# A change to a kernel

A Trainium2 kernel in raw Bass. Each change is traced through the code before it is run; then its result is given, and at the end why.

## The inputs

The reference program's inputs, by name, type and shape:

~~~text
L0_attn_hidden_states: float32 [4, 1024, 256]
L0_attn_Wqa: float32 [256, 192]
L0_attn_Wqb: float32 [192, 2048]
L0_attn_Wkva: float32 [256, 128]
L0_attn_Wkvb: float32 [64, 3072]
L0_attn_Wo: float32 [2048, 256]
L0_ffn_gate_w: float32 [16, 256]
L0_ffn_w_gate_up: float32 [16, 256, 352]
L0_ffn_w_down: float32 [16, 176, 256]
L0_ffn_shared_gate_up: float32 [256, 704]
L0_ffn_shared_down: float32 [352, 256]
~~~

## The kernel

This version passes the check below. Parts that the changes do not touch are left out, as marked.

~~~python
from collections import namedtuple
from contextlib import ExitStack
import numpy as np
import concourse.bass as bass
from concourse import mybir
ALU = mybir.AluOpType
ACT = mybir.ActivationFunctionType
AX_X = mybir.AxisListType.X
F32, F16, BF16 = mybir.dt.float32, mybir.dt.float16, mybir.dt.bfloat16
I32, U32 = mybir.dt.int32, mybir.dt.uint32
ds = bass.ds
P = 128
B, S, D = 4, 1024, 256
# ... lines 14 to 17 left out
NT = B * TB
KD = D // P
NQ = H * HD
E, I_E, TOPK = 16, 176, 2
# ... lines 22 to 24 left out
LIST = NT * P + P
DUMMY = E * LIST
NMT = (NT * P * TOPK) // P + E
ROW = 2 * D + 2
# ... lines 29 to 41 left out
class Tile:
    def __init__(self, off, b=None):
        self.off, self.b = off, b
        self.i = off % TB
    def at(self, k):
        return Tile(self.off + k, self.b)
    def count(self, per, k):
        return per * self.off + k if self.b is None else self.b * (per * TB) + (per * self.off + k)
    def pair(self, per):
        n = per * (self.off // 2 + 1)
        return n if self.b is None else self.b * (per * TB // 2) + n
# ... lines 53 to 56 left out
    def row(self):
        return P * self.off if self.b is None else self.b * (P * TB) + P * self.off
    def exists(self):
        return self.b is not None or 0 <= self.off < NT
class Steps:
    def __init__(self, eng, sem, per, first):
        self.eng, self.sem, self.per, self.first, self.n = eng, sem, per, first, 0
    def do(self, ins, after_wait=None):
        self.n += 1
        assert self.n <= self.per
        ins.then_inc(self.sem, 1)
        self.eng.wait_ge(self.sem, self.first(self.per, self.n))
        if after_wait is not None:
            after_wait(self.eng)
PEEL = 4
def sections(eng, emit):
    for off in range(PEEL):
        emit(Tile(off))
    with eng.Fori(0, B - 1) as b:
        for off in range(PEEL, PEEL + TB):
            emit(Tile(off, b))
    for off in range((B - 1) * TB + PEEL, NT + 2):
        emit(Tile(off))
def build(nc, x, wqaT, wqb_peT, wqb_nopeT, wkva, wkT, wvT, wo, gateT, wgu, wd, wsg, wsd,
# ... lines 81 to 83 left out
    with ctx:
        def sb(name, shape, dt):
            return ctx.enter_context(nc.sbuf_tensor(name, shape, dt))
        def sem(name):
            return ctx.enter_context(nc.semaphore(name))
        lists = nc.dram_tensor("lists", [DUMMY + P, ROW], F16, kind="Internal").ap()
# ... lines 90 to 97 left out
        tri16 = sb("tri16", [P, P], F16)
        ones16 = sb("ones16", [P, P], F16)
        iota_e_sb = sb("iota_e_sb", [P, E], F32)
        iota_k_sb = sb("iota_k_sb", [P, E, NT], F32)
        iota_n_sb = sb("iota_n_sb", [1, NMT], F32)
        shapes = [(2, KD, NQ + 2 * C), (2, H // 2, D), (2, KD, 2 * SI), (2, 3, D)]
# ... lines 104 to 109 left out
        wr_sb = sb("wr_sb", [P, 2, KD, E], F16)
        wgu_sb = sb("wgu_sb", [P, KD, E, 2, 2 * I_E], F16)
# ... lines 112 to 117 left out
        f_att, f_natt, f_out, f_sgh, f_sd, f_guh, f_ed = (fac[:, k:k + 1] for k in range(7))
        amax_kv = sb("amax_kv", [P, KD], F32)
# ... lines 120 to 128 left out
        xT = sb("xT", [P, 2, 2, KD, P], F16)
# ... lines 130 to 148 left out
        x1 = sb("x1", [P, 2, D], F32)
        xs2 = sb("xs2", [P, 2, TOPK, ROW], F16)
        x2T = sb("x2T", [P, 2, KD, P], F16)
# ... lines 152 to 154 left out
        hT = sb("hT", [P, 2, 3, P], F16)
        den = sb("den", [P, 2, D], F32)
# ... lines 157 to 163 left out
        picked = sb("picked", [P, 2, E], F16)
        place = sb("place", [P, E], F32)
# ... lines 166 to 168 left out
        used = sb("used", [P, E], F32)
# ... lines 170 to 172 left out
        o_ps = ctx.enter_context(nc.psum_tensor("o_ps", [P, 2, 512], F32))
        tt = [t_ps[:, g, :].bitcast(F16) for g in range(2)]
        st = [s_ps[:, g, :].bitcast(F16) for g in range(4)]
        ot = [o_ps[:, g, :].bitcast(F16) for g in range(2)]
        o_flat = o_ps[:, :, :].rearrange("p a n -> p (a n)")
        names = """c_in w_k w_a w_o w_b c_ready qb_made qb_copied wq_made wq_copied wo_made wo_copied prep
# ... lines 179 to 181 left out
                   o_evs o_ready hi_o lo_o oT_made oT_act oT_dve proj_made x1_done ln2_done x2T_made x2T_ready
                   gu_made lgt_made gate_done hids hid_done hi_h lo_h route_s mask_ready rank_made slot_s slot_done
                   hT_made hT_ready down_made dense_done listed
                   used_ready pads tail_s tab_ready searched gu_amax gu_red gu_scale split
# ... lines 186 to 192 left out
        stored = [sem(f"stored{k}") for k in range(2)]
# ... lines 194 to 202 left out
        r_wqaT, at = cut(ga, 0, 2, D)
        r_pe, at = cut(ga, at, 2, H * ROPE)
        r_nopeT, at = cut(ga, at, H, QL)
        r_wkT, at = cut(ga, at, H, C)
        r_qb, at = cut(ga, at, 2, H * C)
        r_wvT, at = cut(ga, at, H, C)
        r_wsd, at = cut(ga, at, 3, D)
        r_wo, at = cut(gb, 0, H, D)
        r_out, at = cut(gb, at, H // 2, D)
        r_wsg, at = cut(gb, at, KD, 2 * SI)
        r_wr, at = cut(gb, at, KD, E)
        r_wq = work[:, 0:KD * (NQ + 2 * C)].rearrange("p (k n) -> p k n", k=KD)
        QLB = QL - P
        SPLITS = [
# ... lines 217 to 221 left out
            (r_wr, wr_sb[:, 0], wr_sb[:, 1], P, A_R),
        ]
        wgu_v = wgu.rearrange("e (k p) j -> p k e j", k=KD)
        wd_v = wd.rearrange("e (k p) n -> p k e n", p=KE)
        gu_raw = ga.rearrange("p (k e j) -> p k e j", k=KD, e=E)
        d_raw = gb.rearrange("p (k e j) -> p k e j", k=2, e=E)
        gu_w, d_w = work[:, 2 * NPE:2 * NPE + 2 * I_E], work[:, 2 * NPE + 2 * I_E:2 * NPE + 2 * I_E + D]
        SPLIT_STEPS = 3 * KD
# ... lines 230 to 232 left out
        CHUNKS = [(wgu_v[:, k, e:e + E_GU], P, N_GU) for k in range(KD) for e in range(0, E, E_GU)]
        CHUNKS += [(wd_v[:, k, e:e + E_D], KE, N_D) for k in range(2) for e in range(0, E, E_D)]
        XB, YB = 8, 4
# ... lines 236 to 244 left out
        xg, w_at = carve(work, 0, (XB, ROW), F16)
        pT_mem = pT[:, 0, :, :, :].rearrange("p a g n -> p (a g n)").bitcast(F32)
        xgT, p_at = carve(pT_mem, 0, (2, 2, KD, P), F16)
# ... lines 248 to 251 left out
        m_h, _ = carve(x1[:, :, :].rearrange("p a n -> p (a n)"), 0, (2, I_E), F32)
        m_ys, _ = carve(o_sb, 0, (YB, D), F32)
        CT = 4
        c_in, q_at = carve(q_mem, 0, (2, 2, CT * D), F32)
        c_in = c_in.rearrange("p q k (c n) -> p q k c n", c=CT)
        ge, ge_at = carve(q_mem, 0, (NMT, E), F32)
        ge2, ge_at = carve(q_mem, ge_at, (NMT, E), F32)
        ge, ge2 = ge[0:1], ge2[0:1]
        cmp_k, _ = carve(probs[:, 0, :], 0, (E, NT), F32)
        w_e, os_at = carve(os_mem, 0, (NT, E), F32)
        w_d, os_at = carve(os_mem, os_at, (NT, E), F32)
        cnt = sb("cnt", [P, E], F32)
        tiles_e = sb("tiles_e", [P, E], F32)
        ends = sb("ends", [P, E], F32)
        ones_e = sb("ones_e", [P, E], F32)
        jump = sb("jump", [P, E], F32)
        t_row = sb("t_row", [1, NMT], F32)
        t_exp = sb("t_exp", [1, NMT], F32)
        tab = sb("tab", [1, 2, NMT], I32)
        free_i = sb("free_i", [1, E], I32)
        pad, _ = carve(hT[:, :, :, :].rearrange("p a k n -> p (a k n)").bitcast(F32), 0, (ROW,), F16)
        w_s = sb("w_s", [P, NT], F32)
        w_k = sb("w_k", [P, NT, TOPK], F32)
        w_t = sb("w_t", [P, NT], F32)
# ... lines 276 to 281 stand in the diff
                sp.dma_start(dst, src).then_inc(done, 16)
            load(r_nopeT[0:NOPE], wqb_nopeT, s.w_k)
            load(r_wkT[0:NOPE], wkT, s.w_k)
            load(r_wqaT[:, 0, :], wqaT[0:P, :], s.w_a)
            load(r_wqaT[0:QLB, 1, :], wqaT[P:QL, :], s.w_a)
            load(r_pe[:, 0, :], wqb_peT[0:P, :], s.w_a)
            load(r_pe[0:QLB, 1, :], wqb_peT[P:QL, :], s.w_a)
            for k in range(3):
                load(x_sb[:, k, :], x[k * P:(k + 1) * P, :], xin[k])
            load(r_wvT, wvT, s.w_o)
            load(r_wo, wo.rearrange("(h d) n -> d h n", d=VD), s.w_o)
            def store_dense(t):
                sp.wait_ge(s.dense_done, t.count(1, 1))
                own_wait(sp)
                sp.dma_start(dense[ds(t.row(), P), :], den[:, t.off % 2, :]).then_inc(stored[t.off % 2], 16)
            def section(t):
                p, n3 = t.at(-1), t.at(3)
                if p.exists() and n3.exists():
                    sp.wait_ge(s.x1_done, p.count(1, 1))
                    own_wait(sp)
                if n3.exists():
                    sp.dma_start(x_sb[:, n3.off % 4, :], x[ds(n3.row(), P), :]).then_inc(xin[n3.off % 4], 16)
                if t.at(-2).exists():
                    store_dense(t.at(-2))
            for n, (src, rows_, words) in enumerate(CHUNKS):
                if n >= 2:
                    sp.wait_ge(s.searched, n - 1)
                sp.dma_start(stage[0:rows_, n % 2, 0:words], src).then_inc(staged[n % 2], 16)
            sp.wait_ge(s.lo_made, len(SPLITS))
            for k in range(KD):
                load(gu_raw[:, k], wgu_v[:, k], s.w_gu)
            for k in range(2):
# ... lines 314 to 323 stand in the diff
            sp.wait_ge(s.tab_ready, 1)
            def expert_rows(n, q):
                row = sp.value_load(tab[0:1, 0, ds(n, 1)], min_val=0, max_val=DUMMY)
                sp.dma_start(xg[:, q, :], lists[ds(row, P), :]).then_inc(xg_in[q], 16)
            for q in range(XB):
                expert_rows(q, q)
            for par in range(2):
                sp.wait_ge(stored[par], 16 * NT // 2)
            sp.wait_ge(s.down_made, NT)
            load(dense_sb, dense.rearrange("(t p) n -> p t n", p=P), s.dense_in)
            with sp.Fori(1, NMT // XB) as m:
                for q in range(XB):
                    sp.wait_ge(m_out[q], m * 16)
                    own_wait(sp)
                    expert_rows(m * XB + q, q)
            for q in range(XB):
                sp.wait_ge(m_out[q], 16 * (NMT // XB))
            def rows(a, first):
                return a[ds(first, CT * P), :].rearrange("(c p) n -> p c n", p=P)
            NC = NT // CT
            with sp.Fori(0, NC // 2) as m:
                for q in range(2):
                    first = m * (2 * CT * P) + q * CT * P
                    sp.wait_ge(s.c_sum, m * 2 + q + 1)
                    own_wait(sp)
                    sp.dma_start(c_in[:, q, 0], rows(y_exp, first)).then_inc(c_loaded[q], 16)
                    sp.dma_start(c_in[:, q, 1], rows(y_exp, first + NT * P)).then_inc(c_loaded[q], 16)
# ... lines 351 to 359 left out
        def att_loop(eng, t, unit):
# ... lines 361 to 364 left out
            if rounds > 0:
                nc.disable_value_cache = False
                with eng.Fori(1, rounds + 1) as k:
# ... lines 368 to 375 left out
        def _(pe_):
            def mm(o, a, b, start, stop):
                return pe_.matmul(o, a, b, start=start, stop=stop)
            pe_.wait_ge(s.w_k, 16 * 2)
            for h in range(H):
                mm(o_ps[:, h // 8, (h % 8) * C:(h % 8 + 1) * C], r_nopeT[0:NOPE, h, 0:P], r_wkT[0:NOPE, h, :], True, True)
                last = mm(t_ps[0:QLB, h // 8, (h % 8) * C:(h % 8 + 1) * C], r_nopeT[0:NOPE, h, P:QL],
# ... lines 383 to 386 left out
            for m in range(KD):
                for c in range(NQ // 512):
# ... lines 389 to 392 left out
                    mm(s_ps[:, c, :], r_wqaT[:, 0, m * P:(m + 1) * P], src[:, 0, cc], True, False)
                    mm(s_ps[:, c, :], r_wqaT[0:QLB, 1, m * P:(m + 1) * P], src[0:QLB, 1, cc], False,
                       True).then_inc(s.wq_made, 1)
            pe_.wait_ge(s.w_o, 16 * 2)
            for hp in range(H // 2):
                bank = (o_ps if hp % 4 < 2 else t_ps)[:, hp % 2, 0:D]
                if hp >= 4:
                    pe_.wait_ge(s.wo_copied, hp - 3)
                for e in range(2):
                    last = mm(bank[e * C:(e + 1) * C], r_wvT[:, 2 * hp + e, :], r_wo[:, 2 * hp + e, :], True, True)
                last.then_inc(s.wo_made, 1)
            def transposes(bank, rows, done):
                for a in range(2):
                    for k in range(KD):
                        last = pe_.transpose(bank[:, (2 * a + k) * P:(2 * a + k + 1) * P], rows(a, k), id16[:, :])
# ... lines 408 to 419 left out
            def split_product(o, lhs, rhs, done):
                n = len(done)
                first = True
                for k in done:
                    for a, b in ((0, 0), (0, 1), (1, 0)):
                        last = mm(o, lhs(a, k), rhs(b, k), first, k == done[-1] and a == 1)
                        first = False
                return last
            def project(n, bank, c0, w):
                split_product(bank, lambda a, k: xT[:, n.off % 2, a, k, :], lambda b, k: wq[:, b, k, c0:c0 + w],
                              list(range(KD))).then_inc(s.q_made, 1)
# ... lines 431 to 464 left out
            def out_projection(p):
# ... lines 466 to 471 left out
                split_product(t_ps[:, 0, 0:D], lambda a, k: oT[:, a, k, :], lambda b, k: wout[:, b, k, :],
                              list(range(H // 2))).then_inc(s.proj_made, 1)
            def scores(t, u, par, h):
# ... lines 475 to 477 left out
                for g, j0, j1 in halves(i)[h]:
                    base = 1024 * par + s_off(i, g)
                    c0, c1 = j0 * P, j1 * P
                    for a, b in ((0, 0), (0, 1), (1, 0)):
                        last = mm(flat[:, base + c0:base + c1], qT[:, t.off % 2, a, ds((u * G + g) * P, P)], kT[:, b, c0:c1],
                                  a + b == 0, a == 1 and c1 < L)
                    if c1 == L:
                        last = mm(flat[:, base + L - P:base + L], idbf[:, :], maskbf[:, :], False, True)
                if h:
                    last.then_inc(s.s_made, 1)
            def attention(t):
# ... lines 489 to 505 left out
                    pe_.wait_ge(s.x1_done, p.count(1, 1))
                def values(u, par):
                    for h in range(2):
                        pe_.wait_ge(s.lo_p, t.units(2, u, h + 1))
                        for c, (g, j) in enumerate(half_tiles(i, h)):
                            o = o_flat[:, ds((u * G + g) * C, C)]
                            for a, b in ((0, 0), (0, 1), (1, 0)):
                                last = mm(o, pT[:, par, a, h, c * P:(c + 1) * P], ckv[:, b, j, :],
                                          j == 0 and a + b == 0, j == i and a == 1)
                    last.then_inc(s.pv_made, 1)
                def unit(u, par):
                    first = isinstance(u, int) and u == 0
                    for h in range(2):
                        pe_.wait_ge(s.exp_done, t.units(2, u, h + 1))
                        if not first:
                            pe_.wait_ge(s.lo_p, t.units(2, u, h - 1))
                        for c, (g, j) in enumerate(half_tiles(i, h)):
                            last = pe_.transpose(t_ps[:, h, c * P:(c + 1) * P],
                                                 probs[:, par, g * L + j * P:g * L + (j + 1) * P], id32[:, :])
                        last.then_inc(s.p_made, 1)
# ... lines 526 to 532 stand in the diff
                if EARLY_NORMS[i]:
                    norm_transposes(t)
                values(UNITS[i] - 1, 1)
            def shared_up(p):
                if p.at(3).exists():
                    pe_.wait_ge(s.xT_ready, p.at(3).count(1, 1))
# ... lines 539 to 552 stand in the diff
                for a in range(2):
                    for k in range(3):
                        w = min(P, SI - k * P)
                        last = pe_.transpose(tt[0][0:w, (3 * a + k) * P:(3 * a + k + 1) * P],
                                             hs[:, a, k * P:k * P + w], id16[:, :])
                last.then_inc(s.hT_made, 1)
            def shared_down(q):
                pe_.wait_ge(s.mask_ready, q.count(1, 1))
                if q.at(1).exists():
# ... lines 562 to 568 stand in the diff
                split_product(o_ps[:, 0, D:2 * D], lambda a, k: hT[0:rows(k), a, k, :],
                              lambda b, k: wsd_sb[0:rows(k), b, k, :], list(range(3))).then_inc(s.down_made, 1)
            pe_.wait_ge(s.c_ready, 1)
            x_transposes(Tile(0))
            pe_.wait_ge(s.lo_made, 2)
            latent_projections(Tile(0))
            x_transposes(Tile(1))
            pe_.wait_ge(s.xT_ready, 2)
            query_projections(Tile(0))
            q_transposes(Tile(0))
            def section(t):
                n = t.at(1)
                if n.exists():
                    latent_projections(n)
                if t.at(-2).exists():
                    hidden_transposes(t.at(-2))
                if t.at(-1).exists():
                    o_transposes(t.at(-1))
                if n.exists():
                    query_projections(n)
                if t.at(-1).exists():
                    out_projection(t.at(-1))
                if t.exists():
                    attention(t)
                elif t.at(-2).exists():
                    shared_down(t.at(-2))
                if n.exists():
                    q_transposes(n)
                if not (t.exists() and EARLY_NORMS[t.i]):
                    norm_transposes(t)
                if t.at(-1).exists():
                    shared_up(t.at(-1))
            sections(pe_, section)
            pe_.wait_ge(s.split, E * SPLIT_STEPS)
            pe_.wait_ge(s.tab_ready, 1)
            def xg_transposes(n, q, par, m):
                pe_.wait_ge(xg_in[q], m * 16 + 16)
                for a in range(2):
                    for k in range(KD):
# ... lines 608 to 616 stand in the diff
                              lambda b, k: wgu_sb[:, k, ds(e, 1), b, :], list(range(KD))).then_inc(s.m_gu, 1)
            def h_transposes(n, par):
                pe_.wait_ge(s.m_hi, n + 1)
                pe_.wait_ge(s.m_lo, n + 1)
                for a in range(2):
                    for k in range(2):
                        last = pe_.transpose(ot[0][0:KE, (2 * a + k) * P:(2 * a + k + 1) * P],
                                             m_hs[:, par, a, k * KE:(k + 1) * KE], id16[:, :])
                last.then_inc(s.m_hT, 1)
            def expert_down(n, e):
                pe_.wait_ge(s.m_hTs, n + 1)
                pe_.wait_ge(s.m_y, n + 1)
                split_product(o_ps[:, 1, 0:D], lambda a, k: m_hT_sb[:, a, k, :],
# ... lines 630 to 656 stand in the diff
        @block.scalar
        def _(act):
            def copy(o, i):
                return act.copy(o, i)
            def load(dst, src, done):
                act.dma_start(dst, src).then_inc(done, 16)
            for dst, src in ((id32[:, :], ident), (probs[:, 1, 0:P], causal), (probs[:, 0, 0:P], tri),
                             (cos_sb[:, :, :], cos_t), (sin_sb[:, :, :], sin_t), (iota_e_sb[:, :], iota_e),
                             (iota_k_sb[:, :, :], iota_k), (iota_n_sb[:, :], iota_n), (dest_f[:, :], tok_ids)):
                load(dst, src, s.c_in)
            load(r_wq[:, :, NQ:], wkva.rearrange("(k p) n -> p k n", p=P), s.w_b)
            load(r_wsg, wsg.rearrange("(k p) n -> p k n", p=P), s.w_b)
            load(r_wsd[:, 0:2, :], wsd[0:2 * P, :].rearrange("(k p) n -> p k n", p=P), s.w_b)
            load(r_wsd[0:SI - 2 * P, 2, :], wsd[2 * P:SI, :], s.w_b)
            load(r_wr, gateT.rearrange("(k p) n -> p k n", p=P), s.w_b)
            act.wait_ge(s.qb_made, 1)
            copy(r_qb[:, 0, :], o_flat)
            copy(r_qb[0:QLB, 1, :], t_ps[0:QLB, :, :].rearrange("p a n -> p (a n)")).then_inc(s.qb_copied, 1)
            for m in range(KD):
                for c in range(NQ // 512):
                    act.wait_ge(s.wq_made, m * 4 + c + 1)
                    copy(r_wq[:, m, c * 512:(c + 1) * 512], s_ps[:, c, :]).then_inc(s.wq_copied, 1)
            for hp in range(H // 2):
                act.wait_ge(s.wo_made, hp + 1)
                copy(r_out[:, hp, :], (o_ps if hp % 4 < 2 else t_ps)[:, hp % 2, 0:D]).then_inc(s.wo_copied, 1)
            act.wait_ge(s.scales, 1)
            for raw, hi, lo, rows, col in SPLITS:
                act.activation(hi[0:rows], raw[0:rows], ACT.Copy, scale=winv[0:rows, col:col + 1]).then_inc(s.hi_made, 1)
# ... lines 685 to 687 left out
            def norm_copies(t):
                p = t.at(-1)
                if p.exists():
                    act.wait_ge(s.x2T_made, p.count(1, 1))
                    copy(x2T[:, :, :, :].rearrange("p a k n -> p (a k n)"), st[0][:, 0:4 * P]).then_inc(s.x2T_ready, 1)
# ... lines 693 to 717 left out
            def out_hi(p):
                act.wait_ge(s.o_ready, p.count(1, 1))
# ... lines 720 to 723 left out
            def attention(t):
# ... lines 725 to 727 left out
                def exps(u, par, h):
                    if h == 0:
                        act.wait_ge(s.max_ready, t.units(1, u, 1))
                    for g, j0, j1 in halves(i)[h]:
                        base = 1024 * par + s_off(i, g)
                        part = h if G == 1 else 0
                        last = act.activation(probs[:, par, g * L + j0 * P:g * L + j1 * P], flat[:, base + j0 * P:base + j1 * P],
                                              ACT.Exp, bias=nmax[:, par, g:g + 1], scale=f_att,
                                              accum_out=ssum[:, t.off % 2, part, ds(u * G + g, 1)])
# ... lines 737 to 754 left out
            def hT_copy(q):
# ... lines 756 to 758 left out
                copy(hT[:, :, 0:2, :], src[:, :, 0:2, :]).then_inc(s.hT_ready, 1)
                copy(hT[0:w, :, 2, :], src[0:w, :, 2, :]).then_inc(s.hT_ready, 1)
# ... lines 761 to 766 left out
            def section(t):
                n = t.at(1)
                if n.exists():
                    latent_copies(n)
                if t.at(-2).exists():
                    hT_copy(t.at(-2))
                if t.at(-1).exists():
                    oT_copy(t.at(-1))
                if n.exists():
                    query_copies(n)
                if t.exists():
                    attention(t)
                early = t.exists() and EARLY_NORMS[t.i]
                if early:
                    norm_copies(t)
                if n.exists():
                    qT_copies(n, t)
                elif t.exists():
                    out_hi(t)
                if not early:
                    norm_copies(t)
# ... lines 788 to 793 stand in the diff
            act.activation(w_t[:, :], w_t[:, :], ACT.Exp).then_inc(s.w_exp, 1)
            def xg_copy(n, par):
                act.wait_ge(s.m_xT, n + 1)
                copy(xgT[:, par, :, :, :].rearrange("p a k n -> p (a k n)"), tt[par][:, 0:4 * P]).then_inc(s.m_xTs, 1)
            def expert_gate(n, par):
                act.wait_ge(s.m_gu, n + 1)
                act.activation(m_g[:, :], s_ps[:, par, 0:I_E], ACT.Tanh, scale=f_guh).then_inc(s.m_gate, 1)
                act.wait_ge(s.m_hid, n + 1)
                copy(m_hs[:, par, 0, :], m_h[:, par, :]).then_inc(s.m_hi, 1)
            def y_copy(n, q, m):
                act.wait_ge(s.m_down, n + 1)
                if not (isinstance(m, int) and n < YB):
                    act.wait_ge(m_out[(q + YB) % XB], m * 16 + (0 if q < YB else 16))
                act.activation(m_ys[:, q % YB, :], o_ps[:, 1, 0:D], ACT.Copy, scale=f_ed).then_inc(s.m_y, 1)
            xg_copy(0, 0)
            xg_copy(1, 1)
            expert_gate(0, 0)
            xg_copy(2, 0)
            expert_gate(1, 1)
            xg_copy(3, 1)
            def expert_round(m, q, n):
                last = isinstance(n, int)
                if not last or n + 2 < NMT:
                    expert_gate(n + 2, q % 2)
                if not last or n + 4 < NMT:
                    xg_copy(n + 4, q % 2)
                y_copy(n, q, m)
            for q in range(XB):
                expert_round(0, q, q)
            with act.Fori(1, NMT // XB - 1) as m:
                for q in range(XB):
                    expert_round(m, q, m * XB + q)
            for q in range(XB):
                expert_round(NMT // XB - 1, q, NMT - XB + q)
            NC = NT // CT
            with act.Fori(0, NC // 2) as m:
                for q in range(2):
                    act.wait_ge(s.c_sum, m * 2 + q + 3)
                    first = m * (2 * CT * P) + q * CT * P
                    act.dma_start(out[ds(first, CT * P), :].rearrange("(c p) n -> p c n", p=P),
                                  dense_sb[:, ds(m * (2 * CT) + q * CT, CT), :]).then_inc(s.c_out, 16)
            act.wait_ge(s.c_out, 16 * NC)
        @block.vector
        def _(dve):
# ... lines 838 to 842 left out
            def at(per, k):
                return k
# ... lines 845 to 848 left out
            dve.tensor_copy(tri16[:, :], probs[:, 0, 0:P])
            dve.memset(ones16[:, :], 1.0)
# ... lines 851 to 853 left out
            dve.tensor_scalar(used[:, :], iota_e_sb[:, :], float(LIST), None, ALU.mult)
# ... lines 855 to 884 left out
            def scales(cols):
                link(dve.tensor_scalar(amax_all[:, cols], amax_all[:, cols], 1e-30, None, ALU.max))
                link(dve.tensor_scalar(wamp[:, cols], amax_all[:, cols], 1.0 / WMAX, None, ALU.mult))
                link(dve.reciprocal(winv[:, cols], wamp[:, cols]))
            def split_weights():
                dve.wait_ge(s.amax_reduced, 1)
                scales(slice(0, 6))
                link(dve.tensor_scalar(f_att, wamp[:, A_Q:A_Q + 1], wamp[:, A_KV:A_KV + 1], HD ** -0.5, ALU.mult, ALU.mult))
                dve.tensor_scalar(f_natt, f_att, -1.0, None, ALU.mult)
                dve.tensor_scalar(f_out, wamp[:, A_KV:A_KV + 1], wamp[:, A_O:A_O + 1], None, ALU.mult)
                dve.tensor_scalar(f_sgh, wamp[:, A_SG:A_SG + 1], 0.5, None, ALU.mult)
                link(dve.tensor_scalar(f_sd, wamp[:, A_SG:A_SG + 1], wamp[:, A_SG:A_SG + 1], 0.5 / HSCALE, ALU.mult, ALU.mult))
                link(dve.tensor_scalar(f_sd, f_sd, wamp[:, A_SD:A_SD + 1], None, ALU.mult))
                dve.sem_inc(s.scales, 1)
                for k, (raw, hi, lo, rows, col) in enumerate(SPLITS):
                    dve.wait_ge(s.hi_made, k + 1)
                    dve.scalar_tensor_tensor(lo[0:rows], raw[0:rows], winv[0:rows, col:col + 1], hi[0:rows],
                                             ALU.mult, ALU.subtract).then_inc(s.lo_made, 1)
# ... lines 903 to 909 left out
            def expert_scales():
                dve.wait_ge(s.gu_red, 1)
                scales(slice(6, 8))
                dve.tensor_scalar(f_guh, wamp[:, A_GU:A_GU + 1], 0.5, None, ALU.mult)
                link(dve.tensor_scalar(f_ed, wamp[:, A_GU:A_GU + 1], wamp[:, A_GU:A_GU + 1], 0.5 / HSCALE, ALU.mult, ALU.mult))
                link(dve.tensor_scalar(f_ed, f_ed, wamp[:, A_D:A_D + 1], None, ALU.mult))
                dve.sem_inc(s.gu_scale, 1)
            def norm_stats(n, p):
# ... lines 918 to 922 left out
                if p is not None and p.exists():
                    dve.wait_ge(s.x1_done, p.count(1, 1))
                    last = dve.bn_stats(ln_st[:, 1, 0:6], x1[:, p.off % 2, :])
# ... lines 926 to 933 left out
            def expert_rows(p):
                row = xs2[:, p.off % 2]
                dve.wait_ge(s.ln2_done, p.count(2, 2))
                dve.tensor_copy(row[:, 1, 0:2 * D], row[:, 0, 0:2 * D])
                dve.tensor_copy(row[:, :, 2 * D:ROW].bitcast(I32).rearrange("p k o -> p (k o)"), dest_f[:, :]).then_inc(s.row_s, 1)
                dve.wait_ge(s.row_s, p.count(2, 1))
                dve.tensor_scalar(dest_f[:, :], dest_f[:, :], float(P), None, ALU.add).then_inc(s.row_s, 1)
# ... lines 941 to 959 left out
            def out_norm(p):
# ... lines 961 to 964 left out
                if GROUP[p.i] == 1:
                    dve.tensor_tensor(sums, sums, ssum[:, p.off % 2, 1, :], ALU.add).then_inc(s.o_evs, 1)
# ... lines 967 to 971 left out
                dve.tensor_tensor(o_sb[:, :].rearrange("p (h c) -> p h c", c=C), o_flat.rearrange("p (h c) -> p h c", c=C),
                                  rsum[:, :].unsqueeze(2).broadcast_to([P, H, C]), ALU.mult).then_inc(s.o_ready, 1)
# ... lines 974 to 976 left out
            def residual(p):
                dve.wait_ge(s.proj_made, p.count(1, 1))
                dve.scalar_tensor_tensor(x1[:, p.off % 2, :], t_ps[:, 0, 0:D], f_out, x_sb[:, p.off % 4, :],
                                         ALU.mult, ALU.add).then_inc(s.x1_done, 1)
            def maxima(t, u, par):
# ... lines 982 to 989 left out
                dve.tensor_scalar(nmax[:, par, 0:G], smax[:, par, 0:G], f_natt, None, ALU.mult).then_inc(s.max_ready, 1)
# ... lines 991 to 1009 left out
            def hidden(p):
                dve.wait_ge(s.gate_done, p.count(1, 1))
                dve.scalar_tensor_tensor(hid[:, :], gate[:, :], 1.0, s_ps[:, 0, 0:SI], ALU.add, ALU.mult).then_inc(s.hids, 1)
                dve.wait_ge(s.hids, p.count(1, 1))
                dve.scalar_tensor_tensor(hid[:, :], hid[:, :], HSCALE, s_ps[:, 1, 0:SI], ALU.mult, ALU.mult).then_inc(s.hid_done, 1)
                dve.wait_ge(s.hi_h, p.count(1, 1))
                dve.tensor_tensor(hs[:, 1, :], hid[:, :], hs[:, 0, :], ALU.subtract).then_inc(s.lo_h, 1)
            def tile_at(ap, p):
                return ap[:, ds(p.off if p.b is None else p.b * TB + p.off, 1), :].rearrange("p a n -> p (a n)")
            def logits(p, st_):
                dve.wait_ge(s.lgt_made, p.count(1, 1))
                st_.do(dve.tensor_scalar(lg[:, p.off % 2, :], o_ps[:, 1, 0:E], wamp[:, A_R:A_R + 1], None, ALU.mult), own_wait)
            def router(p, st_):
                par = p.off % 2
                lg_t, top_t = lg[:, par, :], top8[:, par, :]
                st_.do(dve.max(top_t, lg_t), own_wait)
                st_.do(dve.max_index(top_ix[:, par, :], top_t, lg_t))
                dve.tensor_copy(tile_at(lg_all, p), lg_t)
                dve.tensor_copy(tile_at(top_all, p), top_t[:, 0:TOPK])
                st_.do(dve.tensor_copy(ixf[:, :], top_ix[:, par, 0:2]))
                for k in range(TOPK):
                    st_.do(dve.tensor_scalar(pick[:, par, k, :], iota_e_sb[:, :], ixf[:, k:k + 1], None, ALU.is_equal))
# ... lines 1032 to 1041 stand in the diff
                for k in range(TOPK):
                    st_.do(dve.tensor_tensor_reduce(place_k[:, :], pick[:, par, k, :], place[:, :], 1.0, 0.0, ALU.mult, ALU.add,
                                                    slot_f[:, k:k + 1]))
                if q.at(-2).exists():
# ... lines 1046 to 1051 stand in the diff
            split_weights()
            for n in range(6, 8):
                chunk_magnitude(n)
            latent_lo(Tile(0))
            query_lo(Tile(0))
            expert_magnitudes()
            qT_copies(Tile(0))
            expert_scales()
            def section(t):
                n = t.at(1)
                if n.exists():
                    latent_lo(n)
                if t.at(-1).exists():
                    oT_copy(t.at(-1))
                if n.exists():
                    query_lo(n)
                if t.at(-1).exists():
                    residual(t.at(-1))
                if t.exists():
                    attention(t)
                    out_norm(t)
                else:
                    early_steps(t)
                if n.exists():
                    qT_copies(n)
# ... lines 1077 to 1085 stand in the diff
            dve.tensor_copy(free_i[:, :], used[0:1, :]).then_inc(s.used_ready, 1)
            st_ = Steps(dve, s.tail_s, 15, at)
            st_.do(dve.tensor_scalar(cnt[:, :], iota_e_sb[:, :], -float(LIST), None, ALU.mult))
            st_.do(dve.tensor_tensor(cnt[:, :], cnt[:, :], used[:, :], ALU.add))
            st_.do(dve.tensor_tensor(cmp_k[:, :, :], cnt[:, :].unsqueeze(2).broadcast_to([P, E, NT]), iota_k_sb[:, :, :], ALU.is_gt))
            st_.do(dve.tensor_reduce(tiles_e[:, :], cmp_k[:, :, :], AX_X, ALU.add))
            st_.do(dve.tensor_tensor_scan(ends[:, :], ones_e[:, :], tiles_e[:, :], 0.0, ALU.mult, ALU.add))
            st_.do(dve.tensor_scalar(jump[:, :], tiles_e[:, :], -float(P), float(LIST), ALU.mult, ALU.add))
            st_.do(dve.tensor_tensor(ge[:, :, :], iota_n_sb[:, :].unsqueeze(2).broadcast_to([1, NMT, E]),
                                     ends[0:1, :].unsqueeze(1).broadcast_to([1, NMT, E]), ALU.is_ge))
            st_.do(dve.tensor_reduce(t_exp[:, :], ge[:, :, :], AX_X, ALU.add))
            st_.do(dve.tensor_tensor(ge2[:, :, :], ge[:, :, :], jump[0:1, :].unsqueeze(1).broadcast_to([1, NMT, E]), ALU.mult))
            st_.do(dve.tensor_reduce(t_row[:, :], ge2[:, :, :], AX_X, ALU.add))
            st_.do(dve.scalar_tensor_tensor(t_row[:, :], iota_n_sb[:, :], float(P), t_row[:, :], ALU.mult, ALU.add))
            st_.do(dve.tensor_scalar(t_row[:, :], t_row[:, :], float(DUMMY), None, ALU.min))
            st_.do(dve.tensor_scalar(t_exp[:, :], t_exp[:, :], float(E - 1), None, ALU.min))
            st_.do(dve.tensor_copy(tab[:, 0, :], t_row[:, :]))
            st_.do(dve.tensor_copy(tab[:, 1, :], t_exp[:, :]))
            dve.sem_inc(s.tab_ready, 1)
            link(dve.tensor_tensor(w_d[:, :, :], lg_all[:, :, :], top_all[:, :, 0:1].broadcast_to([P, NT, E]), ALU.subtract))
            link(dve.tensor_tensor(w_t[:, :], top_all[:, :, 1], top_all[:, :, 0], ALU.subtract))
            dve.sem_inc(s.c_w, 1)
            def expert_hidden(n, par):
                dve.wait_ge(s.m_gate, n + 1)
                dve.scalar_tensor_tensor(m_m[:, :], m_g[:, :], 1.0, s_ps[:, par, 0:I_E], ALU.add, ALU.mult).then_inc(s.m_q, 1)
                dve.wait_ge(s.m_q, n + 1)
                dve.scalar_tensor_tensor(m_h[:, par, :], m_m[:, :], HSCALE, s_ps[:, par, I_E:2 * I_E], ALU.mult,
                                         ALU.mult).then_inc(s.m_hid, 1)
# ... lines 1114 to 1120 left out
            with dve.Fori(0, NMT // XB - 1) as m:
                for q in range(XB):
                    n = m * XB + q
                    hT_copy(n)
                    expert_hidden(n + 2, q % 2)
            for n in range(NMT - XB, NMT):
                hT_copy(n)
                if n + 2 < NMT:
                    expert_hidden(n + 2, n % 2)
            dve.wait_ge(s.w_exp, 2)
            link(dve.tensor_reduce(w_s[:, :], w_e[:, :, :], AX_X, ALU.add))
            link(dve.reciprocal(w_k[:, :, 0], w_s[:, :]))
            link(dve.tensor_tensor(w_k[:, :, 1], w_k[:, :, 0], w_t[:, :], ALU.mult))
            dve.wait_ge(s.dense_in, 16)
            NC = NT // CT
            with dve.Fori(0, NC // 2) as m:
                for q in range(2):
                    dve.wait_ge(c_loaded[q], m * 32 + 32)
                    for k in range(TOPK):
                        for c in range(CT):
                            tile = m * (2 * CT) + (q * CT + c)
                            row = dense_sb[:, ds(tile, 1), :].rearrange("p a n -> p (a n)")
                            last = dve.scalar_tensor_tensor(row, c_in[:, q, k, c, :], w_k[:, ds(tile, 1), k], row, ALU.mult, ALU.add)
# ... lines 1144 to 1148 left out
        def _(pool):
            def split_expert(e):
# ... lines 1151 to 1154 left out
                one = ds(e, 1)
                pool.wait_ge(s.gu_scale, 1)
                pool.wait_ge(s.w_gu, 16 * KD)
                pool.wait_ge(s.w_d, 16 * 2)
                for k in range(KD):
# ... lines 1160 to 1162 left out
                    pool.tensor_tensor(gu_w, raw, winv[:, A_GU:A_GU + 1].broadcast_to([P, 2 * I_E]), ALU.mult)
                    step(3 * k + 1, pool.tensor_tensor(d_w[0:KE], raw_d, winv[0:KE, A_D:A_D + 1].broadcast_to([KE, D]), ALU.mult))
# ... lines 1165 to 1168 left out
            def rope(n):
# ... lines 1170 to 1172 left out
                st_.do(pool.tensor_tensor(rot, pe, cos_b, ALU.mult))
                for k in range(2):
                    sin_b = sin_sb[:, n.i, k:ROPE:2].unsqueeze(1).broadcast_to([P, H + 1, ROPE // 2])
                    st_.do(pool.tensor_tensor(rot2[:, :, k:ROPE:2], pe[:, :, 1 - k:ROPE:2], sin_b, ALU.mult))
                st_.do(pool.tensor_tensor(rot, rot, rot2, ALU.add), own_wait)
                st_.do(pool.tensor_copy(ks[:, 0, C:HD], rot[:, H, :]), own_wait)
                st_.do(pool.tensor_copy(qs[:, 0, :, NOPE:HD], rot[:, 0:H, :]))
                pool.tensor_tensor(ks[:, 1, C:HD], rot[:, H, :], ks[:, 0, C:HD], ALU.subtract)
                pool.tensor_tensor(qs[:, 1, :, NOPE:HD], rot[:, 0:H, :], qs[:, 0, :, NOPE:HD], ALU.subtract).then_inc(s.rope_done, 1)
            def norm(n, p):
# ... lines 1183 to 1189 left out
                st_.do(pool.tensor_scalar(var, ln_mv[:, k0:k1, 1], EPS, None, ALU.add), own_wait)
                st_.do(pool.tensor_scalar(y.bitcast(I32), var.bitcast(I32), -0.5, SEED, ALU.mult, ALU.add))
                for _ in range(NEWTON):
                    st_.do(pool.tensor_tensor(u, y, var, ALU.mult))
                    st_.do(pool.tensor_tensor(u, u, y, ALU.mult), own_wait)
                    st_.do(pool.tensor_scalar(u, u, -0.5, 1.5, ALU.mult, ALU.add))
                    st_.do(pool.tensor_tensor(y, y, u, ALU.mult))
# ... lines 1197 to 1200 left out
                if has_p:
                    if p.at(-2).exists():
                        pool.wait_ge(scattered[p.off % 2], p.at(-2).pair(32))
                    row = xs2[:, p.off % 2, 0]
                    parts.append((1, x1[:, p.off % 2, :], row[:, 0:D], row[:, D:2 * D], p, s.ln2_done))
                own_wait(pool)
                for k, src, hi, lo, tile, done in parts:
                    pool.tensor_scalar(xn[:, :], src, ln_mv[:, k, 0:1], ln_w[:, 1, k:k + 1], ALU.subtract, ALU.mult).then_inc(xn_s[k], 1)
# ... lines 1209 to 1219 left out
            def scatter(q):
                par = q.off % 2
                pool.wait_ge(s.slot_done, q.count(1, 1))
                own_wait(pool)
                for k in range(TOPK):
                    pool.indirect_dma_start(lists, bass.IndirectOffsetOnAxis(slot[:, par, k:k + 1], 0), xs2[:, par, k, :],
# ... lines 1226 to 1251 left out
            with pool.Fori(0, NMT // XB) as m:
                for q in range(XB):
                    send(m * XB + q, q)
def kernel(**inputs):
# ... lines 1256 to 1267 left out
    arrays = {
# ... lines 1269 to 1288 left out
        "iota_n": np.arange(NMT, dtype=np.float32)[None, :],
# ... lines 1290 to 1297 left out
~~~

## The check

Each version is built for the chip and then run in the instruction-level simulator with its race detector on. The run must end, and the outputs must be finite and agree with the reference within bounds. A version can fail by a data race, a semaphore race, a deadlock, NaN or inf, wrong values, a read of memory that it has not written, or a refusal by the build. The simulator fills memory that was never written with NaN and refuses most reads of bytes that still belong to an earlier tile.

## Change 1, to the kernel above

~~~diff
--- before.py
+++ after.py
@@ -276,6 +276,11 @@
         def own_wait(eng):
             eng.sem_inc(s.passed, 1)
         block = ctx.enter_context(nc.Block())
+        def write_pads(eng, half):
+            rows = nc.values_load_multi_w_load_instructions(free_i[0:1, half * E // 2:(half + 1) * E // 2],
+                                                            engines=[eng.engine], min_val=0, max_val=DUMMY - P)[1]
+            for row in rows:
+                eng.dma_start(lists[ds(row, P), :], pad[:, :]).then_inc(s.pads, 16)
         @block.sync
         def _(sp):
             def load(dst, src, done):
@@ -314,10 +319,8 @@
                 load(d_raw[0:KE, k], wd_v[:, k], s.w_d)
             sections(sp, section)
             sp.wait_ge(s.used_ready, 1)
+            write_pads(sp, 0)
             sp.dma_start(lists[DUMMY:DUMMY + P, :], pad[:, :]).then_inc(s.pads, 16)
-            for e in range(E):
-                row = sp.value_load(free_i[0:1, e:e + 1], min_val=0, max_val=DUMMY - P)
-                sp.dma_start(lists[ds(row, P), :], pad[:, :]).then_inc(s.pads, 16)
             sp.wait_ge(s.pads, 16 * (E + 1))
             for par in range(2):
                 sp.wait_ge(scattered[par], 16 * TOPK * NT // 2)
@@ -526,7 +529,7 @@
                         if has_next(t, u, 2):
                             scores(t, u + 2, par, h)
                     if isinstance(u, int) and u == 1 and t.at(-2).exists():
-                        pe_.wait_ge(s.slot_done, t.at(-2).count(1, 1))
+                        pe_.wait_ge(s.dense_done, t.at(-2).count(1, 1))
                     if not first:
                         values(u - 1, 1 - par)
                 att_loop(pe_, t, unit)
@@ -539,14 +542,14 @@
                 pe_.wait_ge(s.x2T_ready, p.count(1, 1))
                 if p.b is None and p.off == 0:
                     pe_.wait_ge(s.lo_made, len(SPLITS))
+                if p.at(1).exists():
+                    pe_.wait_ge(s.o_ready, p.at(1).count(1, 1))
+                split_product(o_ps[:, 1, 0:E], lambda a, k: x2T[:, a, k, :], lambda b, k: wr_sb[:, b, k, :],
+                              list(range(KD))).then_inc(s.lgt_made, 1)
                 for g in range(2):
                     last = split_product(s_ps[:, g, 0:SI], lambda a, k: x2T[:, a, k, :],
                                          lambda b, k: wsg_sb[:, b, k, g * SI:(g + 1) * SI], list(range(KD)))
                 last.then_inc(s.gu_made, 1)
-                if p.at(1).exists():
-                    pe_.wait_ge(s.o_ready, p.at(1).count(1, 1))
-                split_product(o_ps[:, 1, 0:E], lambda a, k: x2T[:, a, k, :], lambda b, k: wr_sb[:, b, k, :],
-                              list(range(KD))).then_inc(s.lgt_made, 1)
             def hidden_transposes(q):
                 pe_.wait_ge(s.hi_h, q.count(1, 1))
                 pe_.wait_ge(s.lo_h, q.count(1, 1))
@@ -562,7 +565,7 @@
                     pe_.wait_ge(s.oT_act, q.at(1).count(1, 1))
                     pe_.wait_ge(s.oT_dve, q.at(1).count(1, 1))
                 mm(o_ps[:, 0, 0:E], tri16[:, :], picked[:, q.off % 2, :], True, True)
-                mm(o_ps[:, 0, E:2 * E], ones16[:, :], picked[:, q.off % 2, :], True, True)
+                mm(o_ps[:, 0, E:2 * E], ones16[:, :], picked[:, q.off % 2, :], True, True).then_inc(s.rank_made, 1)
                 pe_.wait_ge(s.hT_ready, q.count(2, 2))
                 def rows(k):
                     return min(P, SI - k * P)
@@ -608,9 +611,8 @@
                         last = pe_.transpose(tt[par][:, (2 * a + k) * P:(2 * a + k + 1) * P],
                                              xg[:, q, a * D + k * P:a * D + (k + 1) * P], id16[:, :])
                 last.then_inc(s.m_xT, 1)
-            def experts_of(n, k):
-                return nc.values_load_multi_w_load_instructions(tab[0:1, 1, ds(n, k)], engines=[mybir.EngineType.PE],
-                                                                min_val=0, max_val=E - 1)[1]
+            def expert_of(n):
+                return pe_.value_load(tab[0:1, 1, ds(n, 1)], min_val=0, max_val=E - 1)
             def expert_up(n, par, e):
                 pe_.wait_ge(s.m_xTs, n + 1)
                 split_product(s_ps[:, par, 0:2 * I_E], lambda a, k: xgT[:, par, a, k, :],
@@ -630,27 +632,35 @@
                               lambda b, k: wd_sb[0:KE, k, ds(e, 1), b, :], list(range(2))).then_inc(s.m_down, 1)
             xg_transposes(0, 0, 0, 0)
             xg_transposes(1, 1, 1, 0)
-            first = experts_of(0, 2)
+            first = [expert_of(n) for n in range(2)]
             expert_up(0, 0, first[0])
             xg_transposes(2, 2, 0, 0)
             expert_up(1, 1, first[1])
             xg_transposes(3, 3, 1, 0)
             nc.disable_value_cache = False
             with pe_.Fori(0, NMT // XB - 1) as m:
-                e = experts_of(m * XB, XB + 2)
+                e = {2: expert_of(m * XB + 2)}
                 for q in range(XB):
                     n = m * XB + q
                     h_transposes(n, q % 2)
                     expert_up(n + 2, q % 2, e[q + 2])
+                    if q < 2:
+                        e[q] = expert_of(n)
+                    if q + 3 < XB + 2:
+                        e[q + 3] = expert_of(n + 3)
                     xg_transposes(n + 4, (q + 4) % XB, q % 2, m + (q + 4) // XB)
                     expert_down(n, e[q])
             nc.disable_value_cache = True
-            e = experts_of(NMT - XB, XB)
+            e = {2: expert_of(NMT - XB + 2)}
             for n in range(NMT - XB, NMT):
                 q = n - (NMT - XB)
                 h_transposes(n, n % 2)
                 if n + 2 < NMT:
                     expert_up(n + 2, n % 2, e[q + 2])
+                if q < 2:
+                    e[q] = expert_of(n)
+                if n + 3 < NMT:
+                    e[q + 3] = expert_of(n + 3)
                 if n + 4 < NMT:
                     xg_transposes(n + 4, (n + 4) % XB, n % 2, (n + 4) // XB)
                 expert_down(n, e[q])
@@ -788,6 +798,8 @@
                 if t.at(-1).exists():
                     shared_act(t.at(-1))
             sections(act, section)
+            act.wait_ge(s.used_ready, 1)
+            write_pads(act, 1)
             act.wait_ge(s.c_w, 1)
             act.activation(w_e[:, :, :].rearrange("p t e -> p (t e)"), w_d[:, :, :].rearrange("p t e -> p (t e)"),
                            ACT.Exp).then_inc(s.w_exp, 1)
@@ -1032,10 +1044,7 @@
                 dve.tensor_tensor(picked[:, par, :], pick[:, par, 0, :], pick[:, par, 1, :], ALU.add).then_inc(s.mask_ready, 1)
             def slots(q):
                 par = q.off % 2
-                dve.wait_ge(s.down_made, q.count(1, 1))
-                if q.at(-2).exists():
-                    dve.wait_ge(stored[par], q.at(-2).pair(16))
-                dve.scalar_tensor_tensor(den[:, par, :], o_ps[:, 0, D:2 * D], f_sd, x1[:, par, :], ALU.mult, ALU.add).then_inc(s.dense_done, 1)
+                dve.wait_ge(s.rank_made, q.count(1, 1))
                 st_ = Steps(dve, s.slot_s, 5, q.count)
                 st_.do(dve.tensor_tensor(place[:, :], o_ps[:, 0, 0:E], used[:, :], ALU.add))
                 st_.do(dve.tensor_tensor(used[:, :], used[:, :], o_ps[:, 0, E:2 * E], ALU.add))
@@ -1046,6 +1055,10 @@
                     dve.wait_ge(scattered[par], q.at(-2).pair(32))
                 st_.do(dve.tensor_copy(slot[:, par, :], slot_f[:, :]))
                 dve.sem_inc(s.slot_done, 1)
+                dve.wait_ge(s.down_made, q.count(1, 1))
+                if q.at(-2).exists():
+                    dve.wait_ge(stored[par], q.at(-2).pair(16))
+                dve.scalar_tensor_tensor(den[:, par, :], o_ps[:, 0, D:2 * D], f_sd, x1[:, par, :], ALU.mult, ALU.add).then_inc(s.dense_done, 1)
             norm_stats(Tile(0), None)
             norm_stats(Tile(1), None)
             largest_magnitudes()
@@ -1077,9 +1090,13 @@
                 if t.at(-1).exists():
                     steps = Steps(dve, s.route_s, 6, t.at(-1).count)
                     logits(t.at(-1), steps)
+                    if not t.exists():
+                        expert_rows(t.at(-1))
+                        router(t.at(-1), steps)
                     hidden(t.at(-1))
-                    expert_rows(t.at(-1))
-                    router(t.at(-1), steps)
+                    if t.exists():
+                        expert_rows(t.at(-1))
+                        router(t.at(-1), steps)
             sections(dve, section)
             dve.memset(pad[:, 0:2 * D], 0.0)
             dve.memset(pad[:, 2 * D:ROW].bitcast(I32), 2 * NY)
~~~

### Trace

1. Hunks in order.
 - `write_pads(eng, half)`: loads E//2 row numbers from `free_i` and issues as many DMAs of `pad` into `lists`, adding 16 to `s.pads` each.
 - SP tail: the 16-trip loop becomes `write_pads(sp, 0)`.
 - PE attention: the wait at u == 1 goes from `slot_done` to `dense_done`.
 - `shared_up`: the logits product (o_ps bank 1, cols 0:E) now precedes the gate/up products (s_ps banks 0 and 1).
 - `shared_down`: the ones16 matmul increments `rank_made`.
 - Expert phase on PE: one `value_load` per expert, issued just ahead of use.
 - ACT tail: `write_pads(act, 1)` after a `used_ready` wait.
 - `slots`: the wait at its head becomes `rank_made`; the `den` computation goes to the end.
 - DVE section: `expert_rows` and `router` go before `hidden` when t does not exist.

2. Pads. E = 16, so half 0 takes `free_i[0:1, 0:8]` and half 1 takes 8:16. SP issues 8 + 1 DMAs and ACT issues 8, which is 17 in all. SP waits for `16 * (E + 1)` = 272 = 17 × 16. The target is the full sum, so mixing two queues on one semaphore leaves no ambiguous intermediate value. Both engines wait `used_ready` >= 1, which the `free_i` copy increments. The `pad` memsets stand ahead of that copy on DVE, and SP relied on the same increment. ACT now reads what SP read, after the same wait.

3. Could ACT be stuck there? `used_ready` comes from DVE after its sections, and ACT reaches the wait after its own sections. DVE's next need of ACT is `w_exp`, which comes later. SP needs ACT's pads before it goes on, and ACT issues them before waiting on `c_w`. No cycle.

4. Expert indices. NT = 32, so NMT = 64 + 16 = 80. In the loop, e[2] is loaded first. At q = 0, `expert_up` takes e[2], then e[0] and e[3] are loaded and `expert_down` takes e[0]. At q = 1: e[3] used, e[1] and e[4] loaded, e[1] used. At q = 4: e[6] used (loaded at q = 3), e[7] loaded, e[4] used. At q = 7: e[9] used (loaded at q = 6), and q + 3 = 10 loads nothing. In the last round, n = 72 to 79: `expert_up` runs to q = 5 and takes e[7], which was loaded at q = 4 where n + 3 = 79 < 80. Every key exists before use. `tab` is complete before `tab_ready`, which PE waits on. Fewer values are live than with a load of ten.

5. `shared_up`. Does moving the `o_ready` wait ahead make a cycle? In section t, p = t - 1 and the wait is for `o_ready` of tile t. DVE's `out_norm(t)` follows `attention(t)`, and its inputs are the `values` products PE issued earlier in the section. DVE needs nothing from this `shared_up` before that. The wait is met.
 Bank use: after `lgt_made` PE moves to s_ps, while DVE reads o_ps bank 1 in `logits`. Different banks. `hidden_transposes` later waits `lo_h`, and `logits` is ahead of `hidden` on DVE in both branches, so that wait still covers the logits read.

6. DVE order when t does not exist. `route_s` counts logits 1, max 2, max_index 3, ixf 4, picks 5 and 6; `Steps(..., 6, ...)` is used up exactly. `expert_rows` waits `ln2_done`, which had to precede the x2T transposes behind the logits. `hidden` waits `gate_done` from ACT, fed by `gu_made`, and does not depend on the router. Harmless.

7. `slots`. `rank_made` stands in the printed names, so it is allocated. Its increment hangs on the second matmul; the Trainium skill's TensorE page says matmuls complete in program order, so the tri16 result is there too. The count is `q.count(1, 1)` with one increment per tile. `slot_s` takes place, used, two reductions, copy: 5, as declared. Bytes 0:E and E:2E of bank 0 are therefore correctly produced.

8. What does PE do just after the increment? The lines are:
 `mm(o_ps[:, 0, E:2 * E], ones16..., True, True).then_inc(s.rank_made, 1)`
 `pe_.wait_ge(s.hT_ready, q.count(2, 2))`
 `split_product(o_ps[:, 0, D:2 * D], ...)`.
 The last writes columns 256 to 511 of o_ps index 0. `o_ps` is [P, 2, 512] F32, so index 0 is 2048 bytes per partition, exactly one bank. Columns 0:32 hold the ranks and 256:512 the down product: disjoint bytes, one bank, all four quadrants.

9. Meanwhile DVE, released by `rank_made`, runs
 `dve.tensor_tensor(place, o_ps[:, 0, 0:E], used, ALU.add)` and
 `dve.tensor_tensor(used, used, o_ps[:, 0, E:2 * E], ALU.add)`.
 Does anything hold PE's nine matmuls until these reads end? The only wait between is `hT_ready`, incremented by ACT's `hT_copy(q)`, and that copy waits on nothing printed from `slots`; lines 756 to 758 are unseen. ACT calls `hT_copy(t.at(-2))` early in section t, before `attention(t)`, so it is normally met before `shared_down`. Does anything hold DVE's reads until the product ends? The `down_made` wait did that, at the head of `slots`; it now stands after `slot_done`. So neither side is ordered against the other.

10. Real numbers for q = 0, in section t = 2. `rank_made` reaches 1; PE issues 3 × 3 = 9 matmuls of 256 columns into bank 0, about 1 us at the warm rate, while DVE starts its first read of bank 0 on the semaphore. The same pattern returns for q = 1 through 31. The PSUM page says a TensorE write and a VectorE read in one bank × quadrant at once collide even on disjoint columns, that the hardware does not stall, and that the reader mostly gets wrong data. The `first_mm` of the product clears only bits, so the rank data themselves would survive; the simultaneous access is the fault.

11. Remaining places. The `den` step at the end reads columns 256:512 after `down_made`, which is sound, and `x1` of that parity is overwritten only by a later DVE `residual`. PE's u == 1 wait on `dense_done` covers every read in `slots`, so `values` does not overwrite the bank early. `slot_done` still follows the `slot` copy's own wait, so the pool scatter is safe. No deadlock: DVE waits `down_made` after `slot_done`, and PE's product does not need DVE's slots.

12. Weighing. The pads, expert loads, logits order and router order all close. The open fault is that `slots` reads o_ps bank 0 after `rank_made` while PE writes the down product into that same bank, with no wait either way. It is met at the first tile, long before any output. The forecast is a PSUM bank conflict reported as a data race. The remaining doubt is whether unseen waits in `hT_copy` order the two, or whether disjoint columns of one bank go unreported.

Verdict before the run: it fails with a data race (chance of passing: 17 in 100).

### Result

The version failed with a data race.

~~~text
PsumBankConflict: PSUM bank conflict (core 0): DVE READ(o_ps) and the earlier PE WRITE(o_ps) both use PSUM bank 6, partitions 0-31, and nothing orders them: the earlier instruction is PE instruction #16761 and engine DVE is only synchronized with PE instructions through #16752.
Prior Instruction I-10265 :  PE Matmult out=[dt.float32@o_ps_set+256:[[1024, 128], [1, 256]]] in=[dt.float16@weights_set+16128:[[17152, 96], [1, 256]], dt.float16@hT_set+640:[[768, 96], [1, 128]]] start_tensor_calc=False stop_tensor_calc=True tile_size=(128, 128) tile_position=(0, 0)  update:S[down_made]++1
Current Instruction I-19802 : DVE TensorTensor wait:S[rank_made]>=31 out=[dt.float32@place_set:[[16, 128], [1, 16]]] in=[dt.float32@o_ps_set:[[1024, 128], [1, 16]], dt.float32@used_set:[[16, 128], [1, 16]]] op=AluOpType.add  update:S[slot_s]++1
~~~

## Trying a fix

Steps 9 and 10 found it: PE #16761 is the product's last matmul (`o_ps` from column 256, `down_made`), while DVE's read holds only `rank_made` and knows PE through #16752, nine matmuls earlier. The report's `rank_made>=31` is q = 30 in the drain, not step 10's q = 0.

~~~diff
--- before.py
+++ after.py
@@ -1046,4 +1046,5 @@
                 par = q.off % 2
                 dve.wait_ge(s.rank_made, q.count(1, 1))
+                dve.wait_ge(s.down_made, q.count(1, 1))
                 st_ = Steps(dve, s.slot_s, 5, q.count)
                 st_.do(dve.tensor_tensor(place[:, :], o_ps[:, 0, 0:E], used[:, :], ALU.add))
@@ -1056,5 +1057,4 @@
                 st_.do(dve.tensor_copy(slot[:, par, :], slot_f[:, :]))
                 dve.sem_inc(s.slot_done, 1)
-                dve.wait_ge(s.down_made, q.count(1, 1))
                 if q.at(-2).exists():
                     dve.wait_ge(stored[par], q.at(-2).pair(16))
~~~

With `down_made` awaited at the head of `slots`, all nine product matmuls precede both rank reads, and `den` stays covered. The product needs nothing from the same tile's `slots`, and the version before the change waited there too, so a deadlock is unlikely. Slots still precede `den`. The remaining risk is a later fault in the drain, the pads or the expert loads, which the first stop hid. Chance of passing: 85 in 100.

The patched version passed the check.

The run confirms that waiting `down_made` before the rank reads closes the fault, though not on a chip. The patch cures it but gives up the rank reads' head start on the product; the kept `rank_made` wait adds no order, since PE increments it before `down_made`. Another place is a PE wait for `slot_s` at `q.count(5, 2)` before `split_product`; left-out lines decide whether that deadlocks.

## Why change 1 failed

The deciding rule is on the Trainium skill's PSUM page: a TensorE write and a VectorE read in one bank and quadrant at the same time collide even on disjoint columns. Before the change, `dve.wait_ge(s.down_made, q.count(1, 1))` at the head of `slots` kept them apart. On a chip, an overlap would raise error 1004 and mostly return wrong data to the reader.

The trace in hindsight. The forecast of the trace was right. Steps 8 and 9 decided it.

Step 12's "It is met at the first tile" is false: the first report is for tile 30. Step 10's account of q = 0 and its "The same pattern returns for q = 1 through 31" are not borne out, since tiles 0 to 29 went unreported; step 9's conclusion is shown for tile 30 only. The call of `shared_down` inside `attention` is left out, so the reason is not printed.

Step 3's "DVE's next need of ACT is `w_exp`" is false: `expert_hidden` waits `m_gate` from ACT before it. Step 11's "overwritten only by a later DVE `residual`" is false: `m_h` is carved from `x1`, and DVE writes it in the expert phase. Neither of these two changes its conclusion.

Step 9 rested on left-out `hT_copy` lines. The result settles that nothing there orders tile 30's pair, and that disjoint columns of one bank are reported. The patched version's pass shows that no second fault stood behind this one under the check.

To carry over. When a wait is advanced from the last to an earlier matmul of a sequence so that a VectorE or ScalarE access can start sooner, check whether the matmuls issued after that increment write the same PSUM bank and quadrant, even in other columns, and whether anything else orders them against that access.
